# A change to a kernel

A Trainium2 kernel in Tile for eight cores. Each change is traced through the code before it is run; then its result is given, and at the end why.

## The inputs

From the reference program:

~~~python
kernel_name = 'mk_seq_preln_d1_jaxref_r4_57722a'
~~~

The reference program's inputs, by name, type and shape, before any split over the cores:

~~~text
L0_attn_y_all: bfloat16 [2, 2048, 256]
L0_attn_Wq: bfloat16 [256, 256]
L0_attn_bq: bfloat16 [256]
L0_attn_Wk: bfloat16 [256, 256]
L0_attn_bk: bfloat16 [256]
L0_attn_Wv: bfloat16 [256, 256]
L0_attn_bv: bfloat16 [256]
L0_attn_Wo: bfloat16 [256, 256]
L0_attn_bo: bfloat16 [256]
L0_ffn_W_r: bfloat16 [256, 256]
L0_ffn_W_k: bfloat16 [256, 256]
L0_ffn_W_v: bfloat16 [256, 256]
L0_ffn_mu_r: bfloat16 [256]
L0_ffn_mu_k: bfloat16 [256]
~~~

## The kernel

This version passes the check below.

~~~python
import contextlib
import concourse.bass as bass
import concourse.tile as tile
from concourse import mybir
from concourse.libnrt import PhysicalAddress, get_dma_mask_from_physical, logical_to_physical_core_id
from concourse.masks import make_identity
F32 = mybir.dt.float32
BF16 = mybir.dt.bfloat16
ALU = mybir.AluOpType
ACTF = mybir.ActivationFunctionType
AX = mybir.AxisListType
POOL = mybir.EngineType.Pool
T = 2048
D = 256
EPS = 1e-5
NEG = -1e30
SHIFT = 16.0
ROW_LO = 1e-29
ROW_HI = 1e36
GROUP = [list(range(8))]
def input_shard_spec():
    return {}
def rank_phys(arm, r):
    lg = arm.logical - arm.logical % 8 + r
    phys = logical_to_physical_core_id(lg % 128, arm.node_id_4, trn_type="TRN2")
    return PhysicalAddress.from_phys(phys), get_dma_mask_from_physical(arm.pa.phys, phys)
def kernel(tc, ins, outs):
    nc = tc.nc
    x = ins["L0_attn_y_all"]
    out = outs[0]
    pid = nc.partition_id()
    c = pid % 4
    with contextlib.ExitStack() as ctx:
        const = ctx.enter_context(tc.sbuf_pool(name="const", bufs=1))
        work = ctx.enter_context(tc.sbuf_pool(name="work", bufs=4))
        psS = ctx.enter_context(tc.psum_pool(name="psS", bufs=3))
        psA = ctx.enter_context(tc.psum_pool(name="psA", bufs=3))
        psC = ctx.enter_context(tc.psum_pool(name="psC", bufs=2))
        def wtile(n, shape=(128, 2, D), dt=BF16):
            return const.tile(list(shape), dt, name=n)
        edges = wtile("edges", (128, 128))
        x1r = wtile("x1r", (32, D), F32)
        fin = [wtile(f"fin{s}", (128, 8, D)) for s in range(4)]
        flags = wtile("flags", (128, 8), F32)
        nc.vector.memset(flags[:], 1.0)
        nc.vector.memset(edges[:], 0.0)
        nc.vector.memset(x1r[:], 0.0)
        cc = ctx.enter_context(
            tc.collective(replica_groups=GROUP, shared_outs=[t[:] for t in fin + [edges, x1r, flags]], sems=8)
        )
        ET = mybir.EngineType
        ctx.enter_context(tc.manual_schedule(engines={ET.PE, ET.Activation, ET.DVE, ET.Pool, ET.SP}))
        x_sb = wtile("x_sb", (128, 4, 4, D))
        xv = x[:, :, :].rearrange("b (s u p) d -> p s b u d", p=128, u=4)
        w = {}
        def load_x(t, eng, s=slice(0, 4)):
            eng.dma_start(out=x_sb[:, s, t, :], in_=xv[:, s, bass.ds(pid // 4, 1), bass.ds((c + t) % 4, 1), :].rearrange("p s b u d -> p s (b u d)"))
        def load_w(n, eng):
            w[n] = wtile(n)
            eng.dma_start(out=w[n][:], in_=ins["L0_" + n][:, :].rearrange("(h p) d -> p h d", p=128))
        vecs = wtile("vecs", (1, 5, D))
        def load_vec(i, n, eng):
            eng.dma_start(out=vecs[:, i, :], in_=ins["L0_" + n][:].rearrange("(o d) -> o d", o=1))
        load_w("attn_Wq", nc.scalar)
        load_w("attn_Wk", nc.scalar)
        load_vec(0, "attn_bq", nc.scalar)
        load_x(0, nc.sync, slice(0, 2))
        load_x(0, nc.sync, slice(2, 4))
        for t in range(1, 4):
            load_x(t, nc.sync)
        for n in ["attn_Wv", "attn_Wo", "ffn_W_r", "ffn_W_k", "ffn_W_v"]:
            load_w(n, nc.sync)
        nc.scalar.preload_act_table_set("exp_and_others")
        ones = wtile("ones", (128, 512))
        nc.vector.memset(ones[:], 1.0)
        ident = wtile("ident", (128, 128))
        make_identity(nc, ident[:])
        for i, n in enumerate(["attn_bv", "attn_bo", "ffn_mu_r", "ffn_mu_k"]):
            load_vec(1 + i, n, nc.gpsimd)
        sht = wtile("sht", (128, 1), F32)
        nc.vector.memset(sht[:], -SHIFT)
        nhalf = wtile("nhalf", (128, 4), F32)
        nc.vector.memset(nhalf[:], -0.5)
        yT = wtile("yT", (128, 2, 4, 129))
        step = wtile("step", (128, 7 * 128))
        nc.vector.memset(step[:, 0:512], 0.0)
        nc.vector.memset(step[:, 512:], 1.0)
        far = wtile("far", (128, 4, 128))
        nc.vector.tensor_copy(far[:].rearrange("p t i -> p (t i)"), step[:, bass.ds(c * 128, 512)])
        edge = wtile("edge", (128, 20))
        nc.vector.memset(edge[:, 8:10], 0.0)
        edge2 = edge[:].rearrange("p (e k) -> p e k", e=2)[:, :, 0:8]
        nc.vector.memset(yT[:, :, :, 0], 0.0)
        onesf = wtile("onesf", (128, 1), F32)
        nc.vector.memset(onesf[:], 1.0)
        warm = psC.tile([128, 512], F32, tag="c", name="warm")
        def spin(n):
            for i in range(n):
                nc.tensor.matmul(warm[:], lhsT=ones[:, 0:128], rhs=ones[:], start=True, stop=True)
        cp_act, cp_dve = nc.scalar.copy, nc.vector.tensor_copy
        def transposed(dst, src, eng):
            pt = psA.tile([128, 2, D], BF16, tag="a", name="wt")
            for h in range(2):
                for g in range(2):
                    nc.tensor.transpose(pt[:, g, h * 128:(h + 1) * 128], src[:, h, g * 128:(g + 1) * 128], ident[:])
            return lambda: eng(dst[:], pt[:])
        xn = wtile("xn", (128, 4, 4, D))
        xnT = wtile("xnT", (128, 2, 4, 4, 128))
        ln = {}
        def bns(g, tiles):
            ln.setdefault(g, [[], wtile("mv" + g, (128, 3 if g[0] == "k" else 2, 2), F32), []])
            for s, t in tiles:
                st = work.tile([128, 6], F32, tag="st", name="st", bufs=8)
                nc.vector.bn_stats(st[:], x_sb[:, s, t, :])
                ln[g][0].append((s, t))
                ln[g][2].append(st)
        def aggr(g):
            for i, st in enumerate(ln[g].pop()):
                nc.vector.bn_aggr(ln[g][1][:, i, :], st[:])
        def stats(g, tiles):
            bns(g, tiles)
            aggr(g)
        def rstd(g):
            tiles, mv = ln[g]
            n = len(tiles)
            rs = wtile("rs" + g, (128, n), F32)
            nc.vector.tensor_scalar(rs[:], mv[:, :, 1], EPS, 1.0, op0=ALU.add, op1=ALU.mult)
            nc.gpsimd.tensor_tensor(rs[:], rs[:], nhalf[:, 0:n], op=ALU.pow)
            ln[g].append(rs)
        def norm(g):
            tiles, mv, rs = ln[g]
            for i, (s, t) in enumerate(tiles):
                nc.vector.tensor_scalar(xn[:, s, t, :], x_sb[:, s, t, :], mv[:, i, 0:1], rs[:, i:i + 1],
                                        op0=ALU.subtract, op1=ALU.mult)
        def turn(g, dst, eng):
            tiles = ln[g][0]
            pt = psA.tile([128, 2, len(tiles), 128], BF16, tag="a", name="xt")
            for i, (s, t) in enumerate(tiles):
                for h in range(2):
                    nc.tensor.transpose(pt[:, h, i, :], xn[:, s, t, h * 128:(h + 1) * 128], ident[:])
            eng(dst, pt[:])
        def keystats(j):
            stats(f"k{j}", [(j, t) for t in (1, 2, 3)])
        def keyturn(j, eng):
            turn(f"k{j}", xnT[:, :, j, 1:4, :], eng)
        wqT, wkT, wvT = wtile("wqT"), wtile("wkT"), wtile("wvT")
        wqk, wvo = wtile("wqk"), wtile("wvo")
        colv, mu1 = wtile("colv", (128, 8), F32), wtile("mu1", (128, 4), F32)
        bqc = wtile("bqc", (128, 2))
        tq = wtile("tq", (128, 2), F32)
        def columns(p, i):
            for h in range(2):
                nc.tensor.matmul(p[:, h:h + 1], lhsT=vecs[:, i, h * 128:(h + 1) * 128], rhs=ones[0:1, 0:1], start=True, stop=True)
        def prep_q():
            p = psA.tile([128, 2, D], F32, tag="a", name="pqk")
            for m in range(2):
                for k in range(2):
                    nc.tensor.matmul(p[:, m, :], lhsT=wqT[:, k, m * 128:(m + 1) * 128], rhs=wkT[:, k, :],
                                     start=(k == 0), stop=(k == 1))
            nc.scalar.activation(wqk[:], p[:], ACTF.Copy, scale=1.0 / 16)
        def prep_tq(pv):
            for m in range(2):
                for k in range(2):
                    nc.tensor.matmul(pv[:, 2 + m:3 + m], lhsT=wkT[:, k, m * 128:(m + 1) * 128], rhs=bqc[:, k:k + 1],
                                     start=(k == 0), stop=(k == 1))
            nc.scalar.activation(tq[:], pv[:, 2:4], ACTF.Copy, scale=1.0 / 16)
        def prep_vo():
            p = psA.tile([128, 2, D], F32, tag="a", name="pvo")
            for m in range(2):
                for k in range(2):
                    nc.tensor.matmul(p[:, m, :], lhsT=wvT[:, k, m * 128:(m + 1) * 128], rhs=w["attn_Wo"][:, k, :],
                                     start=(k == 0), stop=(k == 1))
            nc.scalar.copy(wvo[:], p[:])
        xb = wtile("xb", (128, 4, D), F32)
        bvo = wtile("bvo", (128, D), F32)
        bvr = wtile("bvr", (128, 2, 128))
        def prep_cols():
            pv = psA.tile([128, 8], F32, tag="a", name="pv")
            for i in range(4):
                columns(pv[:, 2 * i:2 * i + 2], i + 1)
            nc.vector.tensor_copy(colv[:], pv[:])
            nc.vector.tensor_scalar(mu1[:], colv[:, 4:8], -1.0, 1.0, op0=ALU.mult, op1=ALU.add)
            for k in range(2):
                nc.gpsimd.tensor_scalar(bvr[:, k, :], ones[:, 0:128], colv[:, k:k + 1], 1.0, op0=ALU.mult, op1=ALU.mult)
        def prep_bias():
            p = psA.tile([128, D], F32, tag="a", name="pbv")
            for k in range(2):
                nc.tensor.matmul(p[:], lhsT=bvr[:, k, :], rhs=w["attn_Wo"][:, k, :], start=(k == 0), stop=False)
            nc.tensor.matmul(p[:], lhsT=ones[0:1, 0:128], rhs=vecs[:, 2, :], start=False, stop=True)
            nc.scalar.copy(bvo[:], p[:])
        def residual(*slots):
            for s in slots:
                nc.gpsimd.tensor_tensor(xb[:, s, :], x_sb[:, s, 0, :], bvo[:], op=ALU.add)
        wr1, wr2, wk1, wk2, wv2 = (wtile(n) for n in ("wr1", "wr2", "wk1", "wk2", "wv2"))
        wrT = wtile("wrT")
        def prep_mu_pool(o):
            for h in range(2):
                nc.gpsimd.tensor_scalar(wr1[:, h, :], wrT[:, h, :], colv[:, 4 + o + h:5 + o + h], 1.0, op0=ALU.mult, op1=ALU.mult)
                nc.gpsimd.tensor_scalar(wr2[:, h, :], wrT[:, h, :], mu1[:, o + h:o + h + 1], 1.0, op0=ALU.mult, op1=ALU.mult)
        def prep_mu(n, d1, d2, o):
            pt = psA.tile([128, 2, D], BF16, tag="a", name="wt")
            for h in range(2):
                for g in range(2):
                    nc.tensor.transpose(pt[:, g, h * 128:(h + 1) * 128], w[n][:, h, g * 128:(g + 1) * 128], ident[:])
            for h in range(2):
                nc.scalar.activation(d1[:, h, :], pt[:, h, :], ACTF.Copy, scale=colv[:, 4 + o + h:5 + o + h])
                nc.scalar.activation(d2[:, h, :], pt[:, h, :], ACTF.Copy, scale=mu1[:, o + h:o + h + 1])
        aT = wtile("aT", (128, 2, 512))
        x1 = wtile("x1", (128, 4, D), F32)
        def queries(i):
            cols = slice(256 * i, 256 * i + 256)
            for m in range(2):
                if 2 * i + m < 3:
                    p = psS.tile([128, 256], F32, tag="s", name="pa")
                else:
                    p = psA.tile([128, 256], F32, tag="a", name="pa")
                for h in range(2):
                    nc.tensor.matmul(p[:], lhsT=wqk[:, h, m * 128:(m + 1) * 128], rhs=xnT[:, h, 2 * i:2 * i + 2, 0, :],
                                     start=(h == 0), stop=(h == 1))
                if m:
                    nc.vector.tensor_scalar(aT[:, m, cols], p[:], tq[:, m:m + 1], 0.0, op0=ALU.add, op1=ALU.add)
                else:
                    nc.scalar.activation(aT[:, m, cols], p[:], ACTF.Identity, bias=tq[:, m:m + 1])
        pT = [wtile(f"pT{j}", (128, 4, (4 - j) * 128)) for j in range(4)]
        def scores(j, t0, per):
            n = (4 - j) * 128
            ps = psS.tile([128, per, n], F32, tag="s", name="ps")
            for i in range(per):
                t = t0 + i
                for h in range(2):
                    nc.tensor.matmul(ps[:, i, :], lhsT=xnT[:, h, j, t, :], rhs=aT[:, h, j * 128:512],
                                     start=(i == 0 and h == 0), stop=(i == per - 1 and h == 1))
            nc.scalar.activation(pT[j][:, t0:t0 + per, :], ps[:], ACTF.Exp, bias=sht[:])
        def near(j):
            p = pT[j][:, 0, 0:128]
            nc.gpsimd.affine_select(out=p, in_=p, compare_op=ALU.is_ge, fill=0.0,
                                    base=0, pattern=[[1, 128]], channel_multiplier=-1)
        def mask(j):
            p = pT[j][:, 1:4, 0:128]
            nc.vector.tensor_tensor(p, p, far[:, 1:4, :], op=ALU.mult)
        pcs = {}
        def context(s, j0, j1, ts=(0, 1, 2, 3)):
            if s not in pcs:
                pcs[s] = [psC.tile([128, 257], F32, tag="c", name="pc"), 0]
            pc, k = pcs[s]
            for j in range(j0, j1):
                for t in ts:
                    pt = pT[j][:, t, (s - j) * 128:(s - j + 1) * 128]
                    for h in range(2):
                        nc.tensor.matmul(pc[:, h * 128:(h + 1) * 128], lhsT=xn[:, j, t, h * 128:(h + 1) * 128], rhs=pt,
                                         start=(k == 0 and h == 0), stop=False)
                    k += 1
                    nc.tensor.matmul(pc[:, 256:257], lhsT=pt, rhs=ones[:, 0:1], start=False, stop=(k == 4 * s + 4))
            pcs[s][1] = k
        po, ys = {}, {}
        l4 = wtile("l4", (128, 4), F32)
        def send(moves):
            for arm in tc.SwitchCoreId([POOL], n=256):
                r = arm.logical % 8
                for move in moves:
                    dst, src, sem, others = move
                    pa, m = rank_phys(arm, 0)
                    if r == 0:
                        cc.wait_entry_barrier(synchronizes=[others])
                        cc.wait_inc(sem, 3 * 16 + 4 * 8, acquire=[others])
                    else:
                        cc.remote_dma(dst(r), src(r) if callable(src) else src, remote_sem=sem, pid=pa.pnc, routing_id=pa.rid, dma_engine_mask=m)
        def send_flag():
            ok = work.tile([128, 4], F32, tag="ok", name="ok", bufs=1)
            nc.vector.tensor_scalar(ok[:], l4[:], ROW_LO, 1.0, op0=ALU.is_ge, op1=ALU.mult)
            nc.vector.scalar_tensor_tensor(ok[:], l4[:], ROW_HI, ok[:], op0=ALU.is_le, op1=ALU.mult)
            nc.vector.tensor_reduce(flags[:, 0:1], ok[:], axis=AX.X, op=ALU.min)
        def post_a(s):
            pc = pcs[s][0]
            cT = work.tile([128, 2, 128], BF16, tag="cT", name="cT")
            nc.scalar.copy(cT[:], pc[:, 0:256].rearrange("p (h i) -> p h i", h=2))
            rl = work.tile([128, 1], F32, tag="rl", name="rl")
            nc.scalar.copy(l4[:, s:s + 1], pc[:, 256:257])
            nc.vector.reciprocal(rl[:], l4[:, s:s + 1])
            po[s] = cT, rl
        def post_b(s):
            cT, rl = po[s]
            p = psA.tile([128, D], F32, tag="a", name="po")
            for h in range(2):
                nc.tensor.matmul(p[:], lhsT=cT[:, h, :], rhs=wvo[:, h, :], start=(h == 0), stop=(h == 1))
            nc.vector.scalar_tensor_tensor(x1[:, s, :], p[:], rl[:], xb[:, s, :], op0=ALU.mult, op1=ALU.add)
            st = work.tile([128, 6], F32, tag="st1", name="st1")
            nc.vector.bn_stats(st[:], x1[:, s, :])
            mv = work.tile([128, 2], F32, tag="mv1", name="mv1")
            nc.vector.bn_aggr(mv[:], st[:])
            rs = work.tile([128, 1], F32, tag="rs1", name="rs1")
            nc.vector.tensor_scalar(rs[:], mv[:, 1:2], EPS, 1.0, op0=ALU.add, op1=ALU.mult)
            nc.gpsimd.tensor_tensor(rs[:], rs[:], nhalf[:, 0:1], op=ALU.pow)
            ys[s] = mv, rs
        def post_y(s):
            mv, rs = ys[s]
            y = work.tile([128, D], BF16, tag="y", name="y")
            nc.vector.tensor_scalar(y[:], x1[:, s, :], mv[:, 0:1], rs[:], op0=ALU.subtract, op1=ALU.mult)
            ys[s] = y
        def post_c(s):
            pt = psA.tile([128, 2, 128], BF16, tag="a", name="yt")
            for h in range(2):
                nc.tensor.transpose(pt[:, h, :], ys[s][:, h * 128:(h + 1) * 128], ident[:])
            nc.scalar.copy(edge2[:, :, 2 * s:2 * s + 2], pt[:, :, 0:128:127].rearrange("p h e -> p e h"))
            if s == 3:
                nc.gpsimd.tensor_copy(edges[:, 0:8], edge[:, 0:8])
                nc.gpsimd.tensor_copy(edges[:, 80:88], edge[:, 10:18])
            nc.scalar.copy(yT[:, :, s, 1:129], pt[:])
        ff, ths = {}, {}
        ev = edges[:].rearrange("p (e n h) -> p e n h", e=2, h=2)
        def cur(s, part, h):
            if s == "row":
                return ev[:, part, :, h]
            return yT[:, h, s, 1 - part:129 - part]
        row = wtile("row", (32, D))
        def ff_k(s, part):
            n = 32 if s == "row" else 128
            if part == 0:
                ff[s] = psA.tile([128, 2, n], F32, tag="a", name="pk")
            p, wt = ff[s], (wk1, wk2)[part]
            for f in range(2):
                for h in range(2):
                    nc.tensor.matmul(p[:, f, :], lhsT=wt[:, h, f * 128:(f + 1) * 128], rhs=cur(s, part, h),
                                     start=(part == 0 and f == 0 and h == 0), stop=(part == 1 and f == 1 and h == 1))
        def ff_relu(s):
            n = 32 if s == "row" else 128
            rk = work.tile([128, 2, n], BF16, tag=f"rk{n}", name="rk")
            nc.scalar.activation(rk[:], ff[s][:], ACTF.Relu)
            ff[s] = rk
        def ff_sq(s, eng=None):
            n = 32 if s == "row" else 128
            rk = ff[s]
            ka = work.tile([128, 2, n], BF16, tag=f"ka{n}", name="ka")
            (eng or nc.vector).tensor_tensor(ka[:], rk[:], rk[:], op=ALU.mult)
            ff[s] = ka
        def ff_r(s, part):
            n = 32 if s == "row" else 128
            if part == 0:
                ths[s] = psS.tile([n, D], F32, tag="s", name="pr_")
            p, wt = ths[s], (wr1, wr2)[part]
            for h in range(2):
                nc.tensor.matmul(p[:], lhsT=cur(s, part, h), rhs=wt[:, h, :],
                                 start=(part == 0 and h == 0), stop=(part == 1 and h == 1))
        def ff_t(s):
            n = 32 if s == "row" else 128
            th = work.tile([n, D], F32, tag=f"th{n}", name="th")
            nc.scalar.activation(th[:], ths[s][:], ACTF.Tanh, scale=0.5)
            ths[s] = th
        def ff_v(s):
            n = 32 if s == "row" else 128
            p = psC.tile([n, D], F32, tag="c", name="pv_")
            for f in range(2):
                nc.tensor.matmul(p[:], lhsT=ff[s][:, f, :], rhs=wv2[:, f, :], start=(f == 0), stop=(f == 1))
            ff[s] = p
        def ff_o(s):
            n = 32 if s == "row" else 128
            o = work.tile([n, D], F32, tag=f"o{n}", name="o")
            nc.vector.scalar_tensor_tensor(o[:], ths[s][:], 1.0, ff[s][:], op0=ALU.add, op1=ALU.mult)
            ff[s] = o
        def ff_x(s):
            o = ff[s]
            if s == "row":
                nc.vector.tensor_tensor(row[:], o[:], x1r[:], op=ALU.add)
            else:
                nc.vector.tensor_tensor(fin[s][:, 0, :], o[:], x1[:, s, :], op=ALU.add)
        ot = out[:, :, :].rearrange("b (s c p) e -> s p b c e", s=4, c=4)
        def fin_move(s):
            f = fin[s]
            return lambda r: f[:, r, :], f[:, 0, :], cc.sems[s], f[:, 1:, :]
        flag_move = (lambda r: flags[:, r:r + 1], flags[:, 0:1], cc.sems[5], flags[:, 1:])
        first_move = (lambda r: edges[:, 16 * (r % 4) + r // 4 * 8:16 * (r % 4) + r // 4 * 8 + 8],
                      lambda r: edge[:, 0:8], cc.sems[4], edges[:])
        last_move = (lambda r: edges[:, 64 + 16 * ((r + 1) % 4) + r // 4 * 8:72 + 16 * ((r + 1) % 4) + r // 4 * 8],
                     lambda r: edge[:, 10:18] if r % 4 < 3 else edge[:, 8:16], cc.sems[7], edges[:])
        x1r_move = (lambda r: x1r[r % 4 * 8 + r // 4 * 4:r % 4 * 8 + r // 4 * 4 + 4, :], x1r[0:4, :], cc.sems[6], x1r[:])
        def store_own(s):
            nc.sync.dma_start(out=ot[s][1:, 0, 0, :], in_=fin[s][1:, 0, :], cond=(pid == 0))
        def store(s, own=0):
            f, ov = fin[s], ot[s]
            nc.sync.dma_start(out=ov[1:, 0, own:, :], in_=f[1:, own:4, :], cond=(pid == 0))
            nc.sync.dma_start(out=ov[1:, 1, :, :], in_=f[1:, 4:8, :], cond=(pid == 0))
        def store_row():
            nc.sync.dma_start(out=out[:, :, :].rearrange("b (s c p) e -> p c (b s) e", s=4, c=4)[0], in_=row[:], cond=(pid == 0))
        def safe_path():
            mask = wtile("mask", (128, 896))
            nc.gpsimd.memset(mask[:], 0.0)
            nc.gpsimd.affine_select(out=mask[:, 384:], in_=mask[:, 384:], compare_op=ALU.is_ge, fill=NEG,
                                    base=0, pattern=[[-1, 512]], channel_multiplier=1)
            xs = x_sb[:].rearrange("p s t d -> p (s t) d")
            ns = xn[:].rearrange("p s t d -> p (s t) d")
            nT = xnT[:].rearrange("p h s t i -> p h (s t i)")
            xt = wtile("xt_s", (128, D), F32)
            yTs = wtile("yTs", (128, 2, 129))
            sp = [0]
            def ps(shape, dt=F32):
                sp[0] += 1
                pool, tag = ((psA, "a"), (psS, "s"))[sp[0] % 2]
                return pool.tile(shape, dt, tag=tag, name="pss")
            def normed(dst, src):
                st = work.tile([128, 6], F32, tag="st1", name="st")
                mv = work.tile([128, 2], F32, tag="mv1", name="mv")
                nc.vector.bn_stats(st[:], src)
                nc.vector.bn_aggr(mv[:], st[:])
                rs = work.tile([128, 1], F32, tag="rs1", name="rs")
                nc.vector.tensor_scalar(rs[:], mv[:, 1:2], EPS, 1.0, op0=ALU.add, op1=ALU.mult)
                nc.gpsimd.tensor_tensor(rs[:], rs[:], nhalf[:, 0:1], op=ALU.pow)
                nc.vector.tensor_scalar(dst, src, mv[:, 0:1], rs[:], op0=ALU.subtract, op1=ALU.mult)
            def flipped(dst, src):
                pt = ps([128, 2, 128], BF16)
                for h in range(2):
                    nc.tensor.transpose(pt[:, h, :], src[:, h * 128:(h + 1) * 128], ident[:])
                nc.scalar.copy(dst, pt[:])
            for b in range(2):
                nc.gpsimd.dma_start(out=xs, in_=x[b].rearrange("(t p) d -> p t d", p=128))
                for t in range(16):
                    normed(ns[:, t, :], xs[:, t, :])
                    flipped(nT[:, :, t * 128:(t + 1) * 128], ns[:, t, :])
                nc.vector.memset(yTs[:, :, 0:1], 0.0)
                for q in range(16):
                    n = q // 4 + 1
                    p = ps([128, 2, 128])
                    for m in range(2):
                        for h in range(2):
                            nc.tensor.matmul(p[:, m, :], lhsT=wqk[:, h, m * 128:(m + 1) * 128], rhs=nT[:, h, q * 128:(q + 1) * 128],
                                             start=(h == 0), stop=(h == 1))
                    a = work.tile([128, 2, 128], BF16, tag="aTs", name="a")
                    for m in range(2):
                        nc.scalar.activation(a[:, m, :], p[:, m, :], ACTF.Identity, bias=tq[:, m:m + 1])
                    mx = work.tile([128, 4], F32, tag="mxs", name="mx")
                    nm = work.tile([128, 1], F32, tag="nms", name="nm")
                    ls = work.tile([128, 4], F32, tag="lss", name="ls")
                    rl = work.tile([128, 1], F32, tag="rl", name="rl")
                    pr = work.tile([128, 4, 512], BF16, tag="prs", name="pr", bufs=1)
                    def score(j):
                        p = ps([128, 512])
                        for h in range(2):
                            nc.tensor.matmul(p[:], lhsT=a[:, h, :], rhs=nT[:, h, j * 512:(j + 1) * 512],
                                             start=(h == 0), stop=(h == 1 and j < n - 1))
                        if j == n - 1:
                            o = 384 - 128 * (q % 4)
                            nc.tensor.matmul(p[:], lhsT=ident[:], rhs=mask[:, o:o + 512], start=False, stop=True)
                        return p
                    for j in range(n):
                        nc.vector.tensor_reduce(mx[:, j:j + 1], score(j)[:], axis=AX.X, op=ALU.max)
                    nc.vector.tensor_reduce(nm[:], mx[:, 0:n], axis=AX.X, op=ALU.max, negate=True)
                    for j in range(n):
                        nc.scalar.activation(pr[:, j, :], score(j)[:], ACTF.Exp, bias=nm[:], accum_out=ls[:, j:j + 1])
                    nc.vector.tensor_reduce(rl[:], ls[:, 0:n], axis=AX.X, op=ALU.add)
                    nc.vector.reciprocal(rl[:], rl[:])
                    prT = work.tile([128, 16, 128], BF16, tag="prTs", name="prT", bufs=1)
                    for j in range(n):
                        pt = ps([128, 4, 128], BF16)
                        for t in range(4):
                            nc.tensor.transpose(pt[:, t, :], pr[:, j, t * 128:(t + 1) * 128], ident[:])
                        nc.vector.tensor_copy(prT[:, 4 * j:4 * j + 4, :], pt[:])
                    cT = work.tile([128, 2, 128], BF16, tag="cT", name="cT")
                    for h in range(2):
                        p = ps([128, 128])
                        for t in range(q + 1):
                            nc.tensor.matmul(p[:], lhsT=ns[:, t, h * 128:(h + 1) * 128], rhs=prT[:, t, :],
                                             start=(t == 0), stop=(t == q))
                        nc.scalar.copy(cT[:, h, :], p[:])
                    p = ps([128, D])
                    for h in range(2):
                        nc.tensor.matmul(p[:], lhsT=cT[:, h, :], rhs=wvo[:, h, :], start=(h == 0), stop=(h == 1))
                    nc.vector.tensor_tensor(xt[:], xs[:, q, :], bvo[:], op=ALU.add)
                    nc.vector.scalar_tensor_tensor(xt[:], p[:], rl[:], xt[:], op0=ALU.mult, op1=ALU.add)
                    y = work.tile([128, D], BF16, tag="y", name="y")
                    normed(y[:], xt[:])
                    flipped(yTs[:, :, 1:129], y)
                    p = ps([128, 2, 128])
                    for f in range(2):
                        for i, wt in enumerate((wk1, wk2)):
                            for h in range(2):
                                nc.tensor.matmul(p[:, f, :], lhsT=wt[:, h, f * 128:(f + 1) * 128], rhs=yTs[:, h, 1 - i:129 - i],
                                                 start=(i == 0 and h == 0), stop=(i == 1 and h == 1))
                    rk = work.tile([128, 2, 128], BF16, tag="rk", name="rk")
                    nc.scalar.activation(rk[:], p[:], ACTF.Relu)
                    ka = work.tile([128, 2, 128], BF16, tag="ka", name="ka")
                    nc.vector.tensor_tensor(ka[:], rk[:], rk[:], op=ALU.mult)
                    p = ps([128, D])
                    for i, wt in enumerate((wr1, wr2)):
                        for h in range(2):
                            nc.tensor.matmul(p[:], lhsT=yTs[:, h, 1 - i:129 - i], rhs=wt[:, h, :],
                                             start=(i == 0 and h == 0), stop=(i == 1 and h == 1))
                    th = work.tile([128, D], F32, tag="th", name="th")
                    nc.scalar.activation(th[:], p[:], ACTF.Tanh, scale=0.5)
                    p = ps([128, D])
                    for f in range(2):
                        nc.tensor.matmul(p[:], lhsT=ka[:, f, :], rhs=wv2[:, f, :], start=(f == 0), stop=(f == 1))
                    o = work.tile([128, D], F32, tag="o", name="o")
                    nc.vector.scalar_tensor_tensor(o[:], th[:], 1.0, p[:], op0=ALU.add, op1=ALU.mult)
                    ob = work.tile([128, D], BF16, tag="y", name="ob")
                    nc.vector.tensor_tensor(ob[:], o[:], xt[:], op=ALU.add)
                    nc.gpsimd.dma_start(out=out[b, q * 128:(q + 1) * 128, :], in_=ob[:])
                    nc.vector.tensor_copy(yTs[:, :, 0:1], yTs[:, :, 128:129])
        spin(4)
        transposed(wqT, w["attn_Wq"], cp_act)()
        transposed(wkT, w["attn_Wk"], cp_act)()
        pvq = psA.tile([128, 4], F32, tag="a", name="pvq")
        columns(pvq, 0)
        nc.scalar.copy(bqc[:], pvq[:, 0:2])
        spin(2)
        stats("oa", [(0, 0), (1, 0)])
        rstd("oa")
        stats("ob", [(2, 0), (3, 0)])
        rstd("ob")
        prep_q()
        prep_tq(pvq)
        spin(1)
        norm("oa")
        turn("oa", xnT[:, :, 0:2, 0, :], cp_act)
        norm("ob")
        turn("ob", xnT[:, :, 2:4, 0, :], cp_act)
        keystats(0)
        rstd("k0")
        queries(0)
        queries(1)
        scores(0, 0, 1)
        norm("k0")
        scores(1, 0, 1)
        keystats(1)
        rstd("k1")
        keyturn(0, cp_act)
        scores(2, 0, 1)
        prep_cols()
        scores(3, 0, 1)
        out_wv = transposed(wvT, w["attn_Wv"], cp_act)
        bns("k2", [(2, 1), (2, 2)])
        norm("k1")
        bns("k2", [(2, 3)])
        aggr("k2")
        rstd("k2")
        scores(0, 1, 1)
        scores(0, 2, 1)
        out_wv()
        keyturn(1, cp_act)
        scores(0, 3, 1)
        near(0)
        near(1)
        keystats(3)
        rstd("k3")
        mask(0)
        norm("k2")
        prep_vo()
        scores(1, 1, 1)
        scores(1, 2, 1)
        context(0, 0, 1)
        post_a(0)
        keyturn(2, cp_dve)
        scores(1, 3, 1)
        prep_bias()
        residual(0)
        near(2)
        near(3)
        mask(1)
        norm("k3")
        scores(2, 1, 2)
        context(1, 0, 1)
        post_b(0)
        scores(2, 3, 1)
        context(1, 1, 2)
        residual(1)
        residual(2)
        residual(3)
        post_a(1)
        keyturn(3, cp_act)
        mask(2)
        post_y(0)
        context(2, 0, 2)
        post_b(1)
        scores(3, 1, 3)
        transposed(wrT, w["ffn_W_r"], cp_act)()
        post_c(0)
        mask(3)
        out_wv2 = transposed(wv2, w["ffn_W_v"], lambda o, i: nc.scalar.activation(o, i, ACTF.Copy, scale=0.5))
        post_y(1)
        prep_mu_pool(0)
        context(2, 2, 3)
        post_a(2)
        out_wv2()
        context(3, 0, 1)
        post_c(1)
        post_b(2)
        prep_mu("ffn_W_k", wk1, wk2, 2)
        context(3, 1, 3)
        post_y(2)
        context(3, 3, 4)
        post_a(3)
        ff_k(0, 0)
        ff_k(0, 1)
        ff_relu(0)
        post_c(2)
        ff_sq(0, nc.gpsimd)
        post_b(3)
        ff_r(0, 0)
        ff_r(0, 1)
        ff_t(0)
        ff_k(1, 0)
        ff_k(1, 1)
        ff_v(0)
        ff_relu(1)
        ff_o(0)
        ff_x(0)
        store_own(0)
        nc.sync.dma_start(out=x1r[0:4, :], in_=x1[0:1, :, :])
        ff_r(1, 0)
        ff_r(1, 1)
        ff_t(1)
        ff_k(2, 0)
        ff_k(2, 1)
        post_y(3)
        post_c(3)
        ff_relu(2)
        ff_sq(1)
        send_flag()
        send([fin_move(0), first_move, last_move, x1r_move, flag_move])
        store(0, 1)
        ff_v(1)
        ff_r(2, 0)
        ff_r(2, 1)
        ff_k(3, 0)
        ff_k(3, 1)
        ff_o(1)
        ff_sq(2)
        ff_x(1)
        ff_relu(3)
        ff_t(2)
        ff_v(2)
        ff_r(3, 0)
        ff_r(3, 1)
        ff_t(3)
        ff_sq(3)
        ff_v(3)
        ff_o(2)
        ff_x(2)
        ff_o(3)
        ff_x(3)
        good = psA.tile([1, 8], F32, tag="a", name="good")
        nc.tensor.matmul(good[:], lhsT=onesf[:], rhs=flags[:], start=True, stop=True)
        least = wtile("least", (1, 1), F32)
        bad = wtile("bad", (1, 1), mybir.dt.int32)
        ff_k("row", 0)
        ff_r("row", 0)
        ff_k("row", 1)
        ff_relu("row")
        ff_sq("row")
        ff_r("row", 1)
        ff_t("row")
        ff_v("row")
        nc.vector.tensor_reduce(least[:], good[:], axis=AX.X, op=ALU.min)
        nc.vector.tensor_scalar(bad[:], least[:], 127.5, 1.0, op0=ALU.is_lt, op1=ALU.mult)
        ff_o("row")
        ff_x("row")
        send([fin_move(1), fin_move(2), fin_move(3)])
        store_own(1)
        store(1, 1)
        store(2)
        store(3)
        store_row()
        redo = nc.values_load(bad[0:1, 0:1], min_val=0, max_val=1)
        with tc.If(redo > 0):
            safe_path()
~~~

## The check

Each version is built for the chip and then run in the instruction-level simulator with its race detector on. The run must end, and the outputs must be finite and agree with the reference within bounds. A version can fail by a data race, a semaphore race, a deadlock, NaN or inf, wrong values, a read of memory that it has not written, or a refusal by the build. The simulator fills memory that was never written with NaN and refuses most reads of bytes that still belong to an earlier tile. Tile gives a tile its slot at its first write; tiles of one tag take their slots in the order in which the code first writes them, while other ready work may be reordered; a deadlock over slots is found when the kernel is built.

## Change 1, to the kernel above

~~~diff
--- before.py
+++ after.py
@@ -43,8 +43,8 @@
         fin = [wtile(f"fin{s}", (128, 8, D)) for s in range(4)]
         flags = wtile("flags", (128, 8), F32)
         nc.vector.memset(flags[:], 1.0)
-        nc.vector.memset(edges[:], 0.0)
-        nc.vector.memset(x1r[:], 0.0)
+        nc.gpsimd.memset(edges[:], 0.0)
+        nc.gpsimd.memset(x1r[:], 0.0)
         cc = ctx.enter_context(
             tc.collective(replica_groups=GROUP, shared_outs=[t[:] for t in fin + [edges, x1r, flags]], sems=8)
         )
@@ -302,9 +302,6 @@
             for h in range(2):
                 nc.tensor.transpose(pt[:, h, :], ys[s][:, h * 128:(h + 1) * 128], ident[:])
             nc.scalar.copy(edge2[:, :, 2 * s:2 * s + 2], pt[:, :, 0:128:127].rearrange("p h e -> p e h"))
-            if s == 3:
-                nc.gpsimd.tensor_copy(edges[:, 0:8], edge[:, 0:8])
-                nc.gpsimd.tensor_copy(edges[:, 80:88], edge[:, 10:18])
             nc.scalar.copy(yT[:, :, s, 1:129], pt[:])
         ff, ths = {}, {}
         ev = edges[:].rearrange("p (e n h) -> p e n h", e=2, h=2)
@@ -602,8 +599,8 @@
         ff_relu(1)
         ff_o(0)
         ff_x(0)
+        nc.sync.dma_start(out=x1r[0:4, :], in_=x1[0:1, :, :])
         store_own(0)
-        nc.sync.dma_start(out=x1r[0:4, :], in_=x1[0:1, :, :])
         ff_r(1, 0)
         ff_r(1, 1)
         ff_t(1)
@@ -612,9 +609,11 @@
         post_y(3)
         post_c(3)
         ff_relu(2)
+        nc.scalar.copy(edges[:, 0:8], edge[:, 0:8])
+        nc.scalar.copy(edges[:, 80:88], edge[:, 10:18])
         ff_sq(1)
         send_flag()
-        send([fin_move(0), first_move, last_move, x1r_move, flag_move])
+        send([fin_move(0), first_move, last_move, flag_move])
         store(0, 1)
         ff_v(1)
         ff_r(2, 0)
@@ -652,7 +651,7 @@
         nc.vector.tensor_scalar(bad[:], least[:], 127.5, 1.0, op0=ALU.is_lt, op1=ALU.mult)
         ff_o("row")
         ff_x("row")
-        send([fin_move(1), fin_move(2), fin_move(3)])
+        send([x1r_move, fin_move(1), fin_move(2), fin_move(3)])
         store_own(1)
         store(1, 1)
         store(2)
~~~

### Trace

1. The diff, hunk by hunk.
   - Hunk 1: the zeroing of `edges` (128×128 bf16) and `x1r` (32×256 F32) moves from VectorE to GpSimd, still ahead of `tc.collective`.
   - Hunk 2: the two GpSimd copies `edge` → `edges[:, 0:8]` and `edges[:, 80:88]` leave `post_c(3)`.
   - Hunk 3: on the SP queue, the load of `x1r[0:4, :]` from `x1[0:1, :, :]` now precedes `store_own(0)`.
   - Hunk 4: the two `edges` copies reappear on ScalarE after `ff_relu(2)`, and `x1r_move` (`cc.sems[6]`, `x1r[:]`) leaves the first `send`.
   - Hunk 5: `x1r_move` becomes the first move of the second `send`, printed after `ff_o("row")` and `ff_x("row")`.

2. Hunk 1. Is a GpSimd memset legal on these tiles? Both are SBUF, and GpSimd is barred from PSUM only. The memsets remain before the collective, whose `shared_outs` names `edges` and `x1r`, so the zeroing is still registered as an earlier write of shared memory. `flags` stays on VectorE. How the entry signal is built is not printed, but both writers are ordinary tracked instructions on tracked tiles. Nothing here changes an address.

3. Hunks 2 and 4, the `edges` copies. `edge` is 128×20: columns 0:8 are plane e=0 and 10:18 are plane e=1, filled by `nc.scalar.copy(edge2[:, :, 2 * s:2 * s + 2], ...)` for s = 0, 1, 2, 3 at columns 0:2, 2:4, 4:6, 6:8 of each plane. The last fill is in `post_c(3)`, and the new copies come after it in the text, so all sixteen columns have a writer first. Both fill and copy are on ScalarE; the semaphores for a same-engine read after write are generated from tracked accesses, as operands `edge` and `edges` are plain tiles. SBUF to SBUF bf16 is legal for ScalarE.

4. Do those copies collide with remote writes to core 0? First-move columns are `16*(r%4) + r//4*8`: r=1 gives 16, r=2 gives 32, r=3 gives 48, r=4 gives 8, r=7 gives 56. Column 0:8 belongs to r=0 only. Last-move columns are `64 + 16*((r+1)%4) + r//4*8`: r=1 gives 96, r=2 gives 112, r=3 gives 64, r=4 gives 88, r=7 gives 72. Column 80:88 is r=0 only. The sets are disjoint, so the local copies touch bytes that no sender writes.

5. Is the read of `edges` still behind the arrivals and the local copies? `ff_k("row", 0)` reads `ev[:, 0, :, h]` from `edges`. `first_move` and `last_move` stay in the first `send`, whose `cc.wait_inc(sem, 3 * 16 + 4 * 8, acquire=[others])` acquires `edges[:]` before the row matmuls in program text. The ScalarE copies are also before that `send`. The chain from copy and arrival to matmul holds.

6. Hunk 3. `x1[0:1, :, :]` is 4×256 values of partition 0, one row per slot, written by `post_b(0)` to `post_b(3)`; `post_b(3)` precedes `ff_r(0, 0)`, so all four rows have writers before the DMA. `store_own(0)` reads `fin[0]`, unrelated bytes. The two DMAs share only the SP queue, and exchanging them alters no data dependence.

7. Hunk 5: who writes `x1r` on core 0? Locally, the memset writes all 32 rows and the SP DMA writes rows 0:4. Remotely, rank r writes `r % 4 * 8 + r // 4 * 4` for four rows: r=1 gives 8:12, r=2 gives 16:20, r=3 gives 24:28, r=4 gives 4:8, r=5 gives 12:16, r=6 gives 20:24, r=7 gives 28:32. So 28 of 32 rows come from the other cores.

8. Who reads `x1r` on core 0? `nc.vector.tensor_tensor(row[:], o[:], x1r[:], op=ALU.add)` in `ff_x("row")` reads all 32 rows. `store_row()` then sends `row` to the output at the first row of each of the 32 blocks. Which wait stands between the arrivals and this read? Before the change, `x1r_move` in the first `send` made core 0 execute `cc.wait_inc(cc.sems[6], 80, acquire=[x1r[:]])` well ahead of `ff_x("row")`. That acquire was a tracked access to `x1r[:]`, so VectorE's read had to follow it.

9. After the change the order of the text is `ff_o("row")`, `ff_x("row")`, then `send([x1r_move, ...])`. The acquire on `x1r[:]` is now traced after the read. The dependence it creates is write-after-read: Pool's acquire follows VectorE's add. The add itself depends on the memset, the SP DMA into rows 0:4, and `o`, but not on the arrivals.

10. Could another wait cover it? The first `send` on core 0 waits for `sems[0]`, `sems[4]`, `sems[7]` and `sems[5]`, counting other senders' transfers of `fin[0]`, `edges` and `flags`. On a sender, the x1r `remote_dma` now comes later on Pool than those transfers, in the second `SwitchCoreId`. Their arrival therefore says nothing about x1r landing. The Trainium skill's DMA engines page adds that DMAs are not ordered by queue and that only the full completion count shows data has landed.

11. Could the reverse order be guaranteed, read first and write afterwards? A sender's x1r `remote_dma` needs its own `x1r[0:4]` and its Pool stream. No printed line has a sender wait for core 0's `ff_x("row")`. `cc.wait_entry_barrier(synchronizes=[others])` stands only in the `r == 0` branch, so it holds core 0, with no printed signal back to senders. The remote write of rows 4:32 and VectorE's read of those rows are unordered both ways.

12. What would the values be? If the read came early, 28 rows would add the memset zeros in place of `x1`, giving finite but wrong output rows. No NaN arises, since `x1r` was zeroed. That consequence sits behind the unordered pair.

13. Remaining places. The second `send` still waits on distinct semaphores 6, 1, 2, 3, each with its former count of 80, and each sender still issues one transfer per semaphore. Pool waits do not feed the x1r senders, so no cycle appears. Pool tags and slots are unchanged.

14. Weighing. Hunks 1 to 3 and the `edges` copies of hunk 4 close on tracked accesses and disjoint columns. The move of `x1r_move` to the second `send` (hunks 4 and 5) takes away the only wait between the remote writes of `x1r` and `ff_x("row")`, on every schedule. With the race detector on, the expected first report is a data race on core 0's `x1r`; wrong values in the 28 rows are the second candidate.

Verdict before the run: it fails with a data race (chance of passing: 4 in 100).

### Result

The version failed with a data race.

~~~text
concourse.bass_interp.WorkerRaceCondition: Worker process crashed during simulation: 1 (exit code 1)
Worker 1 raised bass_rust.RaceCondition: Multi-core race on x1r_117: prior op issued by core 3, current op issued by core 0 (detected on core 0)
READ(x1r_117) without proper synchronization with prior op WRITE(x1r_117) that updates collective_6_88 to 16, but this READ only waited on collective_6_88 >= 0.
Prior Instruction I-1966 :  PL RemoteDMAHostgenTriggerAnt wait:S[monotonic_255]>=R[Pool_monotonic_255_cnt] out=[dt.float32@x1r_117_set+6144:[[256, 4], [1, 256]]] in=[dt.float32@x1r_117_set:[[256, 4], [1, 256]]] local_sem_update=SyncUpdate(sync_type='semaphore', id=130, ant_name='DMAHOSTGEN1_88', update_mode='sem-add-imm', update_value=16, update_reg=None) dma_engine_masks=[65535] alu_ops=[0] n_srcs=[1] n_dsts=[1] dst_core_ids=[4] dst_routing_ids=[0] dst_write_sems=[107] dst_write_sem_names=['collective_6_88'] src_core_ids=[256] src_read_sems=[256] src_read_sem_names=['']  layer=timed_kernel
Current Instruction I-1935 : DVE TensorTensor wait:S[DVE_88]>=115 out=[dt.bfloat16@row_208_set:[[256, 32], [1, 256]]] in=[dt.float32@o_1933_set:[[256, 32], [1, 256]], dt.float32@x1r_117_set:[[256, 32], [1, 256]]] op=AluOpType.add  update:S[DVE_88]++1 layer=timed_kernel
Prior Instruction Traceback:
File "kernel.py", line 654, in kernel
send([x1r_move, fin_move(1), fin_move(2), fin_move(3)])
File "kernel.py", line 267, in send
cc.remote_dma(dst(r), src(r) if callable(src) else src, remote_sem=sem, pid=pa.pnc, routing_id=pa.rid, dma_engine_mask=m)
Current Instruction Traceback:
File "kernel.py", line 653, in kernel
ff_x("row")
File
~~~

## Trying a fix

Step 9 found this fault. The prior write is core 3's second-send x1r_move: offset 6144 = 24 * 256, rows 24:28. Core 0's TensorTensor into row waits only for DVE_88 >= 115, hence collective_6_88 >= 0. It must be traced after the acquire on x1r.

~~~diff
--- before.py
+++ after.py
@@ -651,6 +651,6 @@
         nc.vector.tensor_scalar(bad[:], least[:], 127.5, 1.0, op0=ALU.is_lt, op1=ALU.mult)
         ff_o("row")
+        send([x1r_move, fin_move(1), fin_move(2), fin_move(3)])
         ff_x("row")
-        send([x1r_move, fin_move(1), fin_move(2), fin_move(3)])
         store_own(1)
         store(1, 1)
~~~

The add now follows the declared count of 80 on sems[6] and must wait for it. No sender's x1r transfer needs core 0's row, and store_row() still follows the add, so no cycle appears. VectorE has no other work between the two places. The remaining risk is a fault hidden behind the first, in the GpSimd memsets or the ScalarE copies into edges; both look tracked and disjoint from the remote writes. Chance of passing: 90 in 100.

The patched version passed the check.

The run confirms that the add traced after the acquire on `x1r` clears the report and that no second fault shows; the patched version was not run on a chip. The patch cures the fault and keeps every part of the change. In the forecast, "both look tracked and disjoint from the remote writes" is false of the memsets: they zero all of `edges` and `x1r`, the remotely written bytes included. No run tested them alone.

## Why change 1 failed

`cc.wait_inc` only declares that a semaphore will gain a count: by default this core's later reads and writes of the `acquire=` buffers wait for it. In the passing kernel `x1r_move` in the first `send` stood ahead of the row add and gave it that wait.

A chip could be harmed too: an early read adds the memset zeros in up to 28 rows. How often the read is early is not run.

The trace in hindsight. The forecast was right. Step 9 decided it by placing the acquire after the read in the text, and steps 7 and 10 showed that nothing else covers the 28 rows.

Step 8 is false in "made core 0 execute": `cc.wait_inc` only declares the gain, and the later reader waits. Step 9 is false in "Pool's acquire follows VectorE's add": by default no Pool instruction runs there. Step 10's "The first `send` on core 0 waits" and step 13's "second `send` still waits" share the error. So does step 13's "Pool waits do not feed the x1r senders": by default `cc.wait_inc` makes no Pool wait. Its conclusion that no cycle appears is borne out by the patched version, which keeps the same moves in the second `send` and ran to its end.

Step 11's claim that the entry barrier "holds core 0" is a guess. Step 12's wrong values are not run: the check stopped at the race, and the patched version lacks that fault.

To carry over. When an acquire through `cc.wait_inc` is moved down the text, check that every read or write of the acquired buffer that must follow the remote writes still comes after it, because by default only later accesses wait.
